# A change to a kernel

A Trainium2 kernel in raw Bass. Each change is traced through the code before it is run; then its result is given, and at the end why.

## The inputs

From the reference program:

~~~python
kernel_name = 'mk_gnn_preln_d4_gnn_r64_ed8ad7'
~~~

The reference program's inputs, by name, type and shape:

~~~text
x: float32 [50000, 256]
src: int32 [12500]
dst: int32 [12500]
edge_weight: float32 [12500]
L1_gnn_W: float32 [256, 256]
L1_gnn_b: float32 [256]
L1_gnn_W1: float32 [256, 256]
L1_gnn_b1: float32 [256]
L1_gnn_W2: float32 [256, 256]
L1_gnn_b2: float32 [256]
L2_gnn_W: float32 [256, 256]
L2_gnn_b: float32 [256]
L3_gnn_W0: float32 [256, 256]
L3_gnn_b0: float32 [256]
L3_gnn_g0: float32 [256]
L3_gnn_beta0: float32 [256]
L3_gnn_W1: float32 [256, 256]
L3_gnn_b1: float32 [256]
L3_gnn_g1: float32 [256]
L3_gnn_beta1: float32 [256]
~~~

## The kernel

This version passes the check below. Parts that the changes do not touch are left out, as marked.

~~~python
from contextlib import ExitStack
import numpy as np
import concourse.bass as bass
from concourse import mybir
P = 128
D = 256
NODES = 50000
EDGES = 12500
LO = 256
HI = 256
TILES = -(-EDGES // P)
EG = 14
EGROUPS = TILES // EG
NG = 12
NROWS = NG * P
# ... lines 16 to 21 stand in the diff
PAD_NODE = HI * LO - 1
NF = 8
N_START, N_LAST, N_DINV, N_DINV2, N_WINV, N_MEAN, N_LASTF = range(7)
RF = 8
R_SRC, R_DST, R_LAST, R_C1, R_C2, R_C3, R_SELF = range(7)
EPS = 1e-5
ALPHA = 0.2
# ... lines 29 to 34 left out
PHASES = [("edges1", EGROUPS), ("edges2", EGROUPS), ("edges3", EGROUPS), ("edges4", EGROUPS),
          ("nodes", NGROUPS)]
class Signal:
    def __init__(self, sem, before, per, step=1):
        self.sem, self.per, self.base, self.step = sem, dict(zip([p for p, _ in PHASES], per)), {}, step
        n = before
        for name, passes in PHASES:
# ... lines 42 to 44 left out
    def at(self, phase, i, k):
        return (i * self.per[phase] + (self.base[phase] + k + 1)) * self.step
    def all(self, phase):
        passes = dict(PHASES)[phase]
        return (self.base[phase] + self.per[phase] * passes) * self.step
def gnn_stack(nc, ins, out, scratch):
    x = ins["x"]
    node_tab, rec_sorted, rec_groups = scratch["node_tab"], scratch["rec_sorted"], scratch["rec_groups"]
    state, table = scratch["state"], scratch["table"]
    column = [scratch[f"column{k}"] for k in range(3)]
    with ExitStack() as ctx:
        def sb(name, shape, dt=F32):
            return ctx.enter_context(nc.sbuf_tensor(name, shape, dt))
        def sem(name):
            return ctx.enter_context(nc.semaphore(name))
        bank = [ctx.enter_context(nc.psum_tensor(f"bank{j}", [P, 512], F32)) for j in range(8)]
        banks = bank
        sum_bank, spread_bank = bank[5:7], bank[7]
# ... lines 63 to 87 left out
        b_sum = sb("b_sum", [P, D])
        g_last = sb("g_last", [P, 2, D])
        beta_last = sb("beta_last", [P, 2, D])
        none_row = sb("none_row", [1, 4 * D])
        rec_land = sb("rec_land", [P, EG * RF])
# ... lines 93 to 99 stand in the diff
        left = sb("left", [P, EG, D])
        turned = sb("turned", [P, EG, D])
        hidden = sb("hidden", [P, 2, EG, P])
        skip = sb("skip", [P, NG, D])
# ... lines 104 to 164 left out
        pre = sb("pre", [P, EG, D])
# ... lines 166 to 168 left out
            return got_flat[:, start:start + n].rearrange(shape, **sizes)
        got_e = at_got(0, EG * D, "p (t f) -> p t f", f=D)
# ... lines 171 to 176 stand in the diff
        tmp = pre[:, :, :].rearrange("p t f -> p (t f)")[:, 0:8 * LO].rearrange(
            "p (n c l) -> p n c l", n=4, c=2)
# ... lines 179 to 219 left out
        E, N = EP, NPAIR
        PRIME = 32
# ... lines 222 to 228 stand in the diff
        eps_added = S("eps_added", [2 * E, 2 * E, E, 2 * E, 4 * N])
        rstd_raw = S("rstd_raw", [0, E, 0, 0, N])
        rstd_ready = S("rstd_ready", [2 * E, 2 * E, E, 2 * E, 4 * N])
        normed = S("normed", [2 * E, 2 * E, E, 2 * E, 4 * N])
        plus_ready = S("plus_ready", [0, E, 0, E, 2 * N])
        turn_done = S("turn_done", [E, 2 * E, 0, 2 * E, 4 * N])
        turned_ready = S("turned_ready", [E, 2 * E, 0, 2 * E, 4 * N])
        hidden_done = S("hidden_done", [0, E, 0, 0, N])
# ... lines 237 to 252 stand in the diff
        moments_ready_l = S("moments_ready_l", [0, 0, 0, 0, N])
        eps_added_l = S("eps_added_l", [0, 0, 0, 0, N])
        rstd_ready_l = S("rstd_ready_l", [0, 0, 0, 0, N])
        normed_l = S("normed_l", [0, 0, 0, 0, N])
        gained = S("gained", [0, 0, 0, 0, N])
        shifted = S("shifted", [0, 0, 0, 0, N])
        silu_ready = S("silu_ready", [0, 0, 0, 0, N])
        out_ready = S("out_ready", [0, 0, 0, 0, N])
# ... lines 261 to 267 stand in the diff
        TURNED = {"edges1": 1, "edges2": 2, "edges3": 0, "edges4": 2, "nodes": 4}
        HIDDEN = {"edges2": 0, "nodes": 1}
# ... lines 270 to 275 stand in the diff
            stage, j = divmod(n, pairs(ph))
            plus = {"edges2": [0], "edges4": [0], "nodes": [1, 2]}.get(ph, [])
            if stage in plus:
                return plus_ready.sem, plus_ready.at(ph, i, plus.index(stage) * pairs(ph) + j)
            return normed.sem, normed.at(ph, i, n)
        def product_read(ph, i, k, back):
# ... lines 282 to 288 left out
            return signal.sem, signal.at(ph, i, index - back * signal.per[ph])
        block = ctx.enter_context(nc.Block())
        @block.sync
        def _(sp):
# ... lines 293 to 316 left out
            for name, to in (("L2_gnn_b", b_sum[:, :]), ("L3_gnn_g1", g_last[:, 0, :]), ("L3_gnn_g1", g_last[:, 1, :]),
                             ("L3_gnn_beta1", beta_last[:, 0, :]), ("L3_gnn_beta1", beta_last[:, 1, :])):
# ... lines 319 to 329 stand in the diff
                         node_rec[:, :, :, :].rearrange("p c l f -> p c (l f)")).then_inc(node_stored, 16)
# ... lines 331 to 334 left out
            sp.dma_start(rec_groups.rearrange("i p f -> p i f"),
                         rec_all[:, :, :].rearrange("p (i t) f -> p i (t f)", i=EGROUPS)).then_inc(rec_grouped, 16)
            sp.wait_ge(rec_grouped, 16)
# ... lines 338 to 392 stand in the diff
                load_nodes(row)
                sp.wait_ge(resid_ready.sem, resid_ready.at(ph, i, NPAIR - 1))
                load_rows(row)
            def store_nodes(i, row):
                sp.wait_ge(out_ready.sem, out_ready.at(ph, i, NPAIR - 1))
                sp.dma_start(out[bass.ds(row, NROWS), :].rearrange("(p t) f -> p t f", p=P),
                             pre[:, 0:NG, :]).then_inc(out_stored.sem, 16)
            sp.wait_ge(normed.sem, normed.all("edges4"))
            sp.wait_ge(gathered.sem, gathered.all("edges4"))
            sp.wait_ge(work_ready.sem, work_ready.all("edges4"))
# ... lines 403 to 410 left out
            store_nodes(NGROUPS - 2, (NGROUPS - 2) * NROWS)
# ... lines 412 to 419 stand in the diff
                pool.sem_inc(s.sem, PRIME)
# ... lines 421 to 463 left out
            def power(ph, i, n, own=None):
# ... lines 465 to 467 left out
                nc.gpsimd.tensor_tensor(var_eps[:, a:b], moments[:, a:b, 1], eps_w[:, a:b],
                                        ALU.add).then_inc(eps_added.sem, 1)
# ... lines 470 to 473 left out
                else:
                    nc.gpsimd.tensor_tensor(rstd[:, a:b], var_eps[:, a:b], minus_half[:, a:b],
                                            ALU.pow).then_inc(rstd_raw.sem, 1)
                    pool.wait_ge(rstd_raw.sem, rstd_raw.at(ph, i, n % pairs(ph)))
                    nc.gpsimd.tensor_tensor(rstd[:, a:b], rstd[:, a:b], own[:, a:b],
                                            ALU.mult).then_inc(rstd_ready.sem, 1)
            def gather_edges(ph, src, field, j):
                pool.sem_inc(pool_past, 1)
                for g in (2 * j, 2 * j + 1):
                    nc.gpsimd.indirect_dma_start(
                        rows[:, g, :] if ph == "edges1" else got_e[:, g, :], None, src,
# ... lines 485 to 501 stand in the diff
                            pool.wait_ge(plus_ready.sem, plus_ready.at(ph, i, j))
                        gather_edges(ph, src, field, j)
            for ph, field, src in (("edges1", R_DST, x), ("edges2", R_LAST, column[0]),
# ... lines 505 to 519 stand in the diff
                for g in (2 * j, 2 * j + 1):
                    nc.gpsimd.indirect_dma_start(
                        got[:, g, :], None, table,
                        bass.IndirectOffsetOnAxis(
                            ap=node_land[:, g * NF + N_LAST:g * NF + N_LAST + 1].bitcast(I32), axis=0),
                        bounds_check=NONE).then_inc(gathered.sem, 16)
            def nodes_slot(i, n, main, before):
                s, j = divmod(n, NPAIR)
                if main:
                    if s == 1:
                        if j == 0:
                            pool.wait_ge(work_ready.sem, work_ready.at(ph, i, 0))
# ... lines 532 to 543 left out
                if main and s == 0:
                    if before:
                        pool.wait_ge(pre_ready.sem, pre_ready.at(ph, i, j - NPAIR))
                    if j == 0:
                        pool.wait_ge(rec_loaded.sem, rec_loaded.at(ph, i, 0))
                    gather_nodes(j)
                m = pair_at(n, 3)
                if before and m is not None:
                    a, b = 2 * m, 2 * m + 2
                    pool.wait_ge(normed_l.sem, normed_l.at(ph, i, m - NPAIR))
                    nc.gpsimd.tensor_tensor(pre[:, a:b, :], pre[:, a:b, :], g_last[:, :, :],
                                            ALU.mult).then_inc(gained.sem, 1)
                    pool.wait_ge(gained.sem, gained.at(ph, i, m - NPAIR))
                    nc.gpsimd.tensor_tensor(pre[:, a:b, :], pre[:, a:b, :], beta_last[:, :, :],
                                            ALU.add).then_inc(shifted.sem, 1)
                if main and s == 1:
                    if j == 0:
                        pool.wait_ge(gathered.sem, gathered.at(ph, i, NG - 1))
                    pool.wait_ge(resid_ready.sem, resid_ready.at(ph, i, j))
# ... lines 563 to 569 stand in the diff
            with pool.Fori(1, NGROUPS) as i:
# ... lines 571 to 575 left out
        def _(act):
# ... lines 577 to 605 left out
            def evacuate(ph, i, n, func):
                a = 2 * (n % pairs(ph))
                ring = turn_ring(ph)
# ... lines 609 to 611 left out
            def evacuate_silu(ph, i, n):
                a = 2 * (n % pairs(ph))
                ring = turn_ring(ph)
# ... lines 615 to 621 left out
            def hide(ph, i, n):
                j = n % pairs(ph)
                ring = prod_ring(ph)
                act.wait_ge(hidden_done.sem, hidden_done.at(ph, i, j))
                for c in range(2):
                    done = nc.scalar.activation(
# ... lines 628 to 640 stand in the diff
                    if (ph, stage) in (("edges1", 0), ("edges2", 1), ("nodes", 0)):
                        evacuate(ph, i, n, ACT.Relu)
                    elif (ph, stage) in (("edges4", 1), ("nodes", 3)):
                        evacuate_silu(ph, i, n)
                    else:
                        evacuate(ph, i, n, ACT.Copy)
                if n >= 1 and HIDDEN.get(ph) == (n - 1) // pairs(ph):
                    hide(ph, i, n - 1)
            def nodes_slot(i, n, main, before):
                m = pair_at(n, 3)
                if before and m is not None:
                    act.wait_ge(shifted.sem, shifted.at("nodes", i, m - NPAIR))
                    nc.scalar.activation(pre[:, 2 * m:2 * m + 2, :], pre[:, 2 * m:2 * m + 2, :],
# ... lines 654 to 664 stand in the diff
                for n in range(SLOTS):
# ... lines 666 to 669 left out
        def _(pe):
# ... lines 671 to 741 left out
            def turn_pair(ph, i, n):
                ring = turn_ring(ph)
# ... lines 744 to 751 left out
            def spread_sources(ph, i, j):
                if j == 0:
                    pe.wait_ge(work_ready.sem, work_ready.at(ph, i, 0))
                pe.wait_ge(same_ready.sem, same_ready.at(ph, i, j - 1))
                for t in range(2):
                    last = turn(spread_bank[:, t * P:t * P + P],
                                rec_now[:, 2 * j + t, R_SRC:R_SRC + 1].to_broadcast([P, P]))
                last.then_inc(src_spread.sem, 1)
            def bank_free(ph, i, n):
                ring, steps = len(prod_ring(ph)), TURNED[ph] * pairs(ph)
                k = n % steps
                back = 1 if n < 0 else 0
# ... lines 764 to 769 left out
            def multiply(ph, i, n, weight, bias=None):
                k = n % (TURNED[ph] * pairs(ph))
                ring = prod_ring(ph)
# ... lines 773 to 783 left out
            def multiply_hidden(ph, i, n):
                a = 2 * (n % pairs(ph))
                ring = prod_ring(ph)
# ... lines 787 to 796 left out
            def multiply_head(ph, i, n):
                j = n % pairs(ph)
                ring = prod_ring(ph)
                pe.wait_ge(hidden_ready.sem, hidden_ready.at(ph, i, j))
                for t in range(2):
                    o = ring[n % len(ring)][:, t * D:t * D + D]
                    for c in range(2):
# ... lines 804 to 821 stand in the diff
            def product_of(ph, i, n):
                weight = WEIGHTS[ph][(n // pairs(ph)) % len(WEIGHTS[ph])]
                if weight is None:
                    multiply_hidden(ph, i, n)
# ... lines 826 to 845 stand in the diff
            with pe.Fori(1, NGROUPS) as i:
# ... lines 847 to 850 left out
        def _(dve):
# ... lines 852 to 865 left out
            v.memset(ones_w[:, :], 1.0)
# ... lines 867 to 873 stand in the diff
            v.memset(node_rec[:, :, :, :], 0.0)
# ... lines 875 to 1038 left out
            def source(ph, n):
                n %= MEASURED[ph] * pairs(ph)
                stage, j = divmod(n, pairs(ph))
                ring = prod_ring(ph)
# ... lines 1043 to 1053 left out
            def add(ph, i, n):
                stage, j = divmod(n, pairs(ph))
                a, b = 2 * j, 2 * j + 2
                ring = prod_ring(ph)
                k = n - pairs(ph)
# ... lines 1059 to 1070 stand in the diff
                    dve.wait_ge(skip_ready.sem, skip_ready.at(ph, i, j))
                    dve.wait_ge(product.sem, product.at(ph, i, k))
                    v.tensor_tensor(resid3[:, a:b, :], from_bank, skip[:, a:b, :],
                                    ALU.add).then_inc(resid_ready.sem, 1)
            def measure(ph, i, n):
                stage, j = divmod(n, pairs(ph))
                if (ph, stage) in (("edges1", 1), ("edges2", 1), ("edges3", 0), ("nodes", 1)):
                    dve.wait_ge(resid_ready.sem, resid_ready.at(ph, i, j))
                if (ph, stage) == ("nodes", 2):
                    dve.wait_ge(resid_ready.sem, resid_ready.at(ph, i, NPAIR + j))
                if (ph, stage) in (("edges4", 1), ("nodes", 3)):
                    dve.wait_ge(product.sem, product.at(ph, i, n - pairs(ph)))
                for g, rows_ in source(ph, n):
                    last = v.bn_stats(stats[:, g, :], rows_)
                last.then_inc(stats_done.sem, 1)
            def aggregate(ph, i, n):
                dve.wait_ge(stats_done.sem, stats_done.at(ph, i, n))
                dve.sem_inc(dve_past, 1)
                for g, _ in source(ph, n):
# ... lines 1090 to 1097 stand in the diff
                                           rstd[:, g:g + 1], ALU.subtract, ALU.mult)
                last.then_inc(normed.sem, 1)
            def relu_plus(ph, i, n, gathered_rows):
                stage, j = divmod(n, pairs(ph))
                a, b = 2 * j, 2 * j + 2
# ... lines 1103 to 1122 stand in the diff
                dve.wait_ge(src_spread.sem, src_spread.at(ph, i, j))
                for t in range(2):
# ... lines 1125 to 1183 stand in the diff
                if main and n == 0:
                    dve.wait_ge(rec_loaded.sem, rec_loaded.at(ph, i, 0))
                    v.tensor_copy(node_now[:, :, :].rearrange("p t f -> p (t f)"),
                                  node_land[:, :]).then_inc(work_ready.sem, 1)
                if before and s == 0:
                    a, b, k = 2 * j, 2 * j + 2, 3 * NPAIR + j
                    ring = prod_ring(ph)
                    if j == 0:
                        dve.wait_ge(out_stored.sem, out_stored.at(ph, i, -2))
                    dve.wait_ge(product.sem, product.at(ph, i, k - SLOTS))
                    v.tensor_tensor(pre[:, a:b, :], ring[k % len(ring)][:, :].rearrange("p (t f) -> p t f", f=D),
                                    got[:, a:b, 3 * D:4 * D], ALU.add).then_inc(pre_ready.sem, 1)
                m = pair_at(n, 6)
                if before and m is not None:
                    a, b = 2 * m, 2 * m + 2
                    dve.wait_ge(silu_ready.sem, silu_ready.at(ph, i, m - NPAIR))
                    v.tensor_tensor(pre[:, a:b, :], resid3[:, a:b, :], pre[:, a:b, :],
                                    ALU.add).then_inc(out_ready.sem, 1)
# ... lines 1202 to 1204 left out
                if before and m is not None:
                    dve.wait_ge(pre_ready.sem, pre_ready.at(ph, i, m - NPAIR))
                    for g in (2 * m, 2 * m + 1):
                        last = v.bn_stats(stats_l[:, g, :], pre[:, g, :])
# ... lines 1209 to 1215 stand in the diff
                if main:
                    aggregate(ph, i, n)
# ... lines 1218 to 1223 left out
                if main and 1 <= n and (n - 1) // NPAIR in (1, 2):
                    if n - 1 == NPAIR:
                        dve.wait_ge(gathered.sem, gathered.at(ph, i, NG - 1))
                    relu_plus(ph, i, n - 1, got[:, :, 0:D] if (n - 1) // NPAIR == 1 else got[:, :, 2 * D:3 * D])
                m = pair_at(n, 2)
                if before and m is not None:
                    dve.wait_ge(rstd_ready_l.sem, rstd_ready_l.at(ph, i, m - NPAIR))
                    for g in (2 * m, 2 * m + 1):
# ... lines 1232 to 1238 stand in the diff
            with dve.Fori(1, NGROUPS) as i:
# ... lines 1240 to 1244 left out
        "L2_gnn_W", "L2_gnn_b", "L3_gnn_W0", "L3_gnn_b0", "L3_gnn_g0", "L3_gnn_beta0", "L3_gnn_W1", "L3_gnn_b1",
        "L3_gnn_g1", "L3_gnn_beta1"]
# ... lines 1247 to 1253 stand in the diff
    from concourse.bass_utils import run_bass_kernel_spmd as _run
# ... lines 1255 to 1261 left out
    scratch = {n: nc.dram_tensor(n, shape, dt).ap() for n, (shape, dt) in _SCRATCH.items()}
# ... lines 1263 to 1265 left out
~~~

## The check

Each version is built for the chip and then run in the instruction-level simulator with its race detector on. The run must end, and the outputs must be finite and agree with the reference within bounds. A version can fail by a data race, a semaphore race, a deadlock, NaN or inf, wrong values, a read of memory that it has not written, or a refusal by the build. The simulator fills memory that was never written with NaN and refuses most reads of bytes that still belong to an earlier tile.

## Change 1, to the kernel above

~~~diff
--- before.py
+++ after.py
@@ -16,6 +16,8 @@
 NGROUPS = -(-NODES // NROWS)
 LAST = NODES - NROWS
 EP, NPAIR = EG // 2, NG // 2
+HALF = 2 * ((EP + 1) // 2)
+HALVES = [(0, HALF), (HALF, EG)]
 BG = 7
 BGROUPS = TILES // BG
 NONE = TILES * P
@@ -93,7 +95,7 @@
         rec_now = sb("rec_now", [P, EG, RF])
         node_land = sb("node_land", [P, NG * NF])
         node_now = sb("node_now", [P, NG, NF])
-        src_before = sb("src_before", [P, 1])
+        rec_before = sb("rec_before", [P, EG, RF])
         rows = sb("rows", [P, EG, D])
         resid = sb("resid", [P, EG, D])
         resid3 = sb("resid3", [P, NG, D])
@@ -171,6 +173,8 @@
         sums = at_got(EG * D, EG * D, "p (t f) -> p t f", f=D)
         same = at_got(2 * EG * D, EG * P, "p (t f) -> p t f", f=P)
         goes_on = at_got(2 * EG * D + EG * P, EG * P, "p (t f) -> p t f", f=P)
+        def message(g):
+            return skip[:, g, :] if g < NG else resid3[:, g - NG, :]
         node_rec = at_got(0, 2 * LO * NF, "p (c l f) -> p c l f", c=2, l=LO)
         w_in = hidden[:, :, :, :].rearrange("p c t r -> p (c t r)")[:, 0:8 * D].rearrange(
             "p (w c n) -> p w c n", w=4, c=2)
@@ -222,7 +226,7 @@
         S = lambda name, per, before=PRIME, step=1: Signal(sem(name), before, per, step)
         rec_loaded = S("rec_loaded", [1, 1, 1, 1, 1], 0, 16)
         work_ready = S("work_ready", [1, 1, 1, 1, 1])
-        rows_loaded = S("rows_loaded", [0, 1, 1, 1, 1], 0, 16)
+        rows_loaded = [S("rows_loaded", [0, 1, 1, 1, 1], 0, 16), S("rows_loaded_rest", [0, 1, 1, 1, 0], 0, 16)]
         gathered = S("gathered", [EG, EG, EG, EG, NG], 0, 16)
         stats_done = S("stats_done", [2 * E, 2 * E, E, 2 * E, 4 * N])
         moments_ready = S("moments_ready", [2 * E, 2 * E, E, 2 * E, 4 * N])
@@ -237,16 +241,16 @@
         hidden_ready = S("hidden_ready", [0, E, 0, 0, N])
         product = S("product", [E, 2 * E, 0, 2 * E, 4 * N])
         resid_ready = S("resid_ready", [E, E, E, 0, 2 * N])
-        resid_stored = S("resid_stored", [1, 1, 1, 0, 0], 1, 16)
+        resid_stored = [S(f"resid_stored{r}", [1, 1, 1, 0, 0], 1, 16) for r in ("", "_rest")]
         src_spread = S("src_spread", [E, E, E, E, 0])
         same_ready = S("same_ready", [E, E, E, E, 0])
-        src_kept = S("src_kept", [1, 1, 1, 1, 0])
+        rec_kept = S("rec_kept", [1, 1, 1, 1, 0])
         message_ready = S("message_ready", [E, E, E, E, 0])
         summed = S("summed", [EG, EG, EG, EG, 0])
         sums_copied = S("sums_copied", [EG, EG, EG, EG, 0])
         biased = S("biased", [0, E, 0, 0, 0])
         leaky_ready = S("leaky_ready", [0, E, 0, 0, 0])
-        table_stored = S("table_stored", [2, 2, 2, 1, 0], 4, 16)
+        table_stored = [S("table_stored", [2, 2, 2, 1, 0], 4, 16), S("table_stored_rest", [2, 2, 2, 1, 0], 1, 16)]
         skip_ready = S("skip_ready", [0, 0, 0, 0, N])
         pre_ready = S("pre_ready", [0, 0, 0, 0, N])
         stats_done_l = S("stats_done_l", [0, 0, 0, 0, N])
@@ -261,7 +265,7 @@
         out_stored = S("out_stored", [0, 0, 0, 0, 1], 1, 16)
         primed = [work_ready, stats_done, moments_ready, eps_added, rstd_raw, rstd_ready, normed, plus_ready,
                   turn_done, turned_ready, hidden_done, hidden_ready, product, resid_ready,
-                  src_spread, same_ready, src_kept, message_ready, summed, sums_copied, biased, leaky_ready,
+                  src_spread, same_ready, rec_kept, message_ready, summed, sums_copied, biased, leaky_ready,
                   skip_ready, pre_ready, stats_done_l, moments_ready_l, eps_added_l, rstd_ready_l, normed_l,
                   gained, shifted, silu_ready, out_ready]
         MEASURED = {"edges1": 2, "edges2": 2, "edges3": 1, "edges4": 2, "nodes": 4}
@@ -270,6 +274,11 @@
         SLOTS = 4 * NPAIR
         def pair_at(n, k):
             return (n - k) // 2 if n >= k and (n - k) % 2 == 0 and (n - k) // 2 < NPAIR else None
+        def steps(ph):
+            return MEASURED[ph] * pairs(ph)
+        def compare_slot(ph, j):
+            return min(j + 1, EP - 1) if ph == "edges3" else j + COMPARE_AFTER
+        COMPARE_AFTER, MESSAGE_AFTER = 5, 6
         def pairs(ph):
             return NPAIR if ph == "nodes" else EP
         def rows_to_turn(ph, i, n):
@@ -319,11 +328,11 @@
                 sp.dma_start(to, ins[name].rearrange("(a n) -> a n", a=1)
                              .to_broadcast([P, D])).then_inc(s_ld, 16)
             sp.wait_ge(s_dve, DVE_NONE_ROW)
-            sp.dma_start(table[NONE:NONE + 1, :], none_row[:, :]).then_inc(table_stored.sem, 16)
+            sp.dma_start(table[NONE:NONE + 1, :], none_row[:, :]).then_inc(table_stored[0].sem, 16)
             for k in range(3):
                 sp.dma_start(column[k][NONE:NONE + 1, :],
-                             none_row[:, k * D:(k + 1) * D]).then_inc(table_stored.sem, 16)
-            for n, s in enumerate((resid_stored, out_stored)):
+                             none_row[:, k * D:(k + 1) * D]).then_inc(table_stored[0].sem, 16)
+            for n, s in enumerate((*resid_stored, table_stored[1], out_stored)):
                 sp.dma_start(scratch["begin"][n:n + 1, :], none_row[:, 0:D]).then_inc(s.sem, 16)
             sp.wait_ge(s_dve, DVE_NODE_REC)
             sp.dma_start(node_tab.rearrange("(c p l) f -> p c (l f)", c=2, p=P),
@@ -338,55 +347,66 @@
             def load_rec(ph, i):
                 sp.dma_start(rec_land[:, :], rec_groups[bass.ds(i, 1), :, :]
                              .rearrange("a p f -> (a p) f")).then_inc(rec_loaded.sem, 16)
-            def load_state(ph, i):
-                sp.dma_start(rows[:, 0:EG, :], state[bass.ds(i, 1), :, :, :]
-                             .rearrange("a p t f -> (a p) t f")).then_inc(rows_loaded.sem, 16)
-            def store_edges(ph, i):
+            def load_state(ph, i, h):
+                a, b = HALVES[h]
+                sp.dma_start(rows[:, a:b, :], state[bass.ds(i, 1), :, a:b, :]
+                             .rearrange("a p t f -> (a p) t f")).then_inc(rows_loaded[h].sem, 16)
+            def store_state(ph, i, h):
+                a, b = HALVES[h]
+                sp.dma_start(state[bass.ds(i, 1), :, a:b, :].rearrange("a p t f -> (a p) t f"),
+                             resid[:, a:b, :]).then_inc(resid_stored[h].sem, 16)
+            def store_table(ph, i, h):
+                a, b = HALVES[h]
                 k = int(ph[-1]) - 1
-                if ph != "edges4":
-                    sp.wait_ge(resid_ready.sem, resid_ready.at(ph, i, EP - 1))
-                    sp.dma_start(state[bass.ds(i, 1), :, :, :].rearrange("a p t f -> (a p) t f"),
-                                 resid[:, 0:EG, :]).then_inc(resid_stored.sem, 16)
                 if ph == "edges2":
-                    sp.wait_ge(leaky_ready.sem, leaky_ready.at(ph, i, EP - 1))
+                    sp.wait_ge(leaky_ready.sem, leaky_ready.at(ph, i, b // 2 - 1))
                 else:
-                    sp.wait_ge(sums_copied.sem, sums_copied.at(ph, i, EG - 1))
+                    sp.wait_ge(sums_copied.sem, sums_copied.at(ph, i, b - 1))
                 what = pre if ph == "edges2" else sums
-                sp.dma_start(table[bass.ds(i * (EG * P), EG * P), k * D:(k + 1) * D]
-                             .rearrange("(t p) f -> p t f", p=P), what[:, 0:EG, :]).then_inc(table_stored.sem, 16)
+                at = bass.ds(i * (EG * P) + a * P, (b - a) * P)
+                sp.dma_start(table[at, k * D:(k + 1) * D].rearrange("(t p) f -> p t f", p=P),
+                             what[:, a:b, :]).then_inc(table_stored[h].sem, 16)
                 if k < 3:
-                    sp.dma_start(column[k][bass.ds(i * (EG * P), EG * P), :]
-                                 .rearrange("(t p) f -> p t f", p=P), what[:, 0:EG, :]).then_inc(table_stored.sem, 16)
-            def load_next(ph, i):
-                sp.wait_ge(work_ready.sem, work_ready.at(ph, i, 0))
-                sp.wait_ge(gathered.sem, gathered.at(ph, i, EG - 1))
-                load_rec(ph, i + 1)
-                if ph != "edges1":
-                    if ph == "edges4":
-                        sp.wait_ge(normed.sem, normed.at(ph, i, EP - 1))
+                    sp.dma_start(column[k][at, :].rearrange("(t p) f -> p t f", p=P),
+                                 what[:, a:b, :]).then_inc(table_stored[h].sem, 16)
+            def edges_pass(ph, i, before, more):
+                if more:
+                    sp.wait_ge(work_ready.sem, work_ready.at(ph, i, 0))
+                    sp.wait_ge(gathered.sem, gathered.at(ph, i, EG - 1))
+                    load_rec(ph, i + 1)
+                for h in range(2):
+                    if before:
+                        store_table(ph, i - 1, h)
+                    if ph != "edges4":
+                        sp.wait_ge(resid_ready.sem, resid_ready.at(ph, i, HALVES[h][1] // 2 - 1))
+                        store_state(ph, i, h)
                     else:
-                        sp.wait_ge(resid_ready.sem, resid_ready.at(ph, i, EP - 1))
-                    load_state(ph, i + 1)
+                        sp.wait_ge(normed.sem, normed.at(ph, i, HALVES[h][1] // 2 - 1))
+                    if more and ph != "edges1":
+                        load_state(ph, i + 1, h)
             for n, (ph, passes) in enumerate(PHASES[:-1]):
                 if n:
                     before = PHASES[n - 1][0]
                     sp.wait_ge(gathered.sem, gathered.all(before))
                     sp.wait_ge(work_ready.sem, work_ready.all(before))
                 load_rec(ph, 0)
-                if n:
-                    sp.wait_ge(resid_stored.sem, resid_stored.all(before))
-                    load_state(ph, 0)
-                with sp.Fori(0, passes - 1) as i:
-                    load_next(ph, i)
-                    store_edges(ph, i)
-                store_edges(ph, passes - 1)
+                for h in range(2):
+                    if n:
+                        sp.wait_ge(resid_stored[h].sem, resid_stored[h].all(before))
+                        load_state(ph, 0, h)
+                edges_pass(ph, 0, False, True)
+                with sp.Fori(1, passes - 1) as i:
+                    edges_pass(ph, i, True, True)
+                edges_pass(ph, passes - 1, True, False)
+                for h in range(2):
+                    store_table(ph, passes - 1, h)
             ph = "nodes"
             def load_nodes(row):
                 sp.dma_start(node_land[:, :], node_tab[bass.ds(row, NROWS), :]
                              .rearrange("(p t) f -> p (t f)", p=P)).then_inc(rec_loaded.sem, 16)
             def load_rows(row):
                 sp.dma_start(rows[:, 0:NG, :], x[bass.ds(row, NROWS), :]
-                             .rearrange("(p t) f -> p t f", p=P)).then_inc(rows_loaded.sem, 16)
+                             .rearrange("(p t) f -> p t f", p=P)).then_inc(rows_loaded[0].sem, 16)
             def next_nodes(i, row):
                 sp.wait_ge(work_ready.sem, work_ready.at(ph, i, 0))
                 sp.wait_ge(gathered.sem, gathered.at(ph, i, NG - 1))
@@ -412,8 +432,9 @@
             sp.wait_ge(out_stored.sem, out_stored.at(ph, NGROUPS - 2, 0))
             store_nodes(NGROUPS - 1, LAST)
             sp.wait_ge(out_stored.sem, out_stored.all(ph))
-            sp.wait_ge(table_stored.sem, table_stored.all("edges4"))
-            sp.wait_ge(resid_stored.sem, resid_stored.all("edges3"))
+            for h in range(2):
+                sp.wait_ge(table_stored[h].sem, table_stored[h].all("edges4"))
+                sp.wait_ge(resid_stored[h].sem, resid_stored[h].all("edges3"))
         @block.gpsimd
         def _(pool):
             for s in primed:
@@ -485,17 +506,18 @@
                         bass.IndirectOffsetOnAxis(
                             ap=rec_land[:, g * RF + field:g * RF + field + 1].bitcast(I32), axis=0),
                         bounds_check=src.shape[0] - 1).then_inc(gathered.sem, 16)
-            def edges_pass(ph, src, field, i, last):
-                for n in range(MEASURED[ph] * EP):
+            def edges_pass(ph, src, field, i, more):
+                for n in range(steps(ph)):
                     if ph == "edges2" and n < EP:
                         if n == 0:
                             pool.wait_ge(work_ready.sem, work_ready.at(ph, i, 0))
                         power(ph, i, n, rec_now[:, :, R_SELF])
                     else:
                         power(ph, i, n)
-                if not last:
-                    pool.wait_ge(rec_loaded.sem, rec_loaded.at(ph, i + 1, 0))
-                    for j in range(EP):
+                    if more and n >= steps(ph) - EP:
+                        j = n - (steps(ph) - EP)
+                        if j == 0:
+                            pool.wait_ge(rec_loaded.sem, rec_loaded.at(ph, i + 1, 0))
                         if ph in ("edges1", "edges3"):
                             pool.wait_ge(resid_ready.sem, resid_ready.at(ph, i, j))
                         else:
@@ -505,15 +527,16 @@
                                    ("edges3", R_LAST, column[1]), ("edges4", R_LAST, column[2])):
                 if ph != "edges1":
                     before = f"edges{int(ph[-1]) - 1}"
-                    pool.wait_ge(table_stored.sem, table_stored.all(before))
+                    for h in range(2):
+                        pool.wait_ge(table_stored[h].sem, table_stored[h].all(before))
                     pool.wait_ge(plus_ready.sem, plus_ready.all(before))
                     pool.wait_ge(resid_ready.sem, resid_ready.all(before))
                 pool.wait_ge(rec_loaded.sem, rec_loaded.at(ph, 0, 0))
                 for j in range(EP):
                     gather_edges(ph, src, field, j)
                 with pool.Fori(0, EGROUPS - 1) as i:
-                    edges_pass(ph, src, field, i, False)
-                edges_pass(ph, src, field, EGROUPS - 1, True)
+                    edges_pass(ph, src, field, i, True)
+                edges_pass(ph, src, field, EGROUPS - 1, False)
             ph = "nodes"
             def gather_nodes(j):
                 pool.sem_inc(pool_past, 1)
@@ -563,7 +586,8 @@
                     nc.gpsimd.tensor_tensor(skip[:, 2 * j:2 * j + 2, :], resid[:, 2 * j:2 * j + 2, :],
                                             got[:, 2 * j:2 * j + 2, D:2 * D],
                                             ALU.add).then_inc(skip_ready.sem, 1)
-            pool.wait_ge(table_stored.sem, table_stored.all("edges4"))
+            for h in range(2):
+                pool.wait_ge(table_stored[h].sem, table_stored[h].all("edges4"))
             pool.wait_ge(plus_ready.sem, plus_ready.all("edges4"))
             for n in range(SLOTS):
                 nodes_slot(0, n, True, False)
@@ -628,13 +652,14 @@
                         hidden[:, c, 2 * j:2 * j + 2, :], ring[n % len(ring)][:, c * D:c * D + D]
                         .rearrange("p (t r) -> p t r", r=P), ACT.Relu, bias=b_gcn[:, c:c + 1])
                 done.then_inc(hidden_ready.sem, 1)
-            def copy_sums(ph, i):
+            def copy_sums(ph, i, g):
                 if ph == "edges2":
-                    act.wait_ge(leaky_ready.sem, leaky_ready.at(ph, i, -1))
-                act.wait_ge(table_stored.sem, table_stored.at(ph, i, -1))
-                for g in range(EG):
-                    act.wait_ge(summed.sem, summed.at(ph, i, g))
-                    nc.scalar.copy(sums[:, g, :], sum_bank[g % 2][:, 0:D]).then_inc(sums_copied.sem, 1)
+                    act.wait_ge(leaky_ready.sem, leaky_ready.at(ph, i, g // 2 - EP))
+                else:
+                    h = g // HALF
+                    act.wait_ge(table_stored[h].sem, table_stored[h].at(ph, i, -1))
+                act.wait_ge(summed.sem, summed.at(ph, i, g))
+                nc.scalar.copy(sums[:, g, :], sum_bank[g % 2][:, 0:D]).then_inc(sums_copied.sem, 1)
             def act_slot(ph, i, n):
                 stage = n // pairs(ph)
                 if n < TURNED[ph] * pairs(ph):
@@ -654,11 +679,19 @@
                                          ACT.Silu).then_inc(silu_ready.sem, 1)
                 if main:
                     act_slot("nodes", i, n)
+            def edges_pass(ph, i, main, before):
+                for n in range(max(TURNED[ph] * EP + 1, EP)):
+                    if before and n < EP:
+                        copy_sums(ph, i - 1, 2 * n)
+                    if main:
+                        act_slot(ph, i, n)
+                    if before and n < EP:
+                        copy_sums(ph, i - 1, 2 * n + 1)
             for ph, passes in PHASES[:-1]:
-                with act.Fori(0, passes) as i:
-                    for n in range(TURNED[ph] * EP + 1):
-                        act_slot(ph, i, n)
-                    copy_sums(ph, i)
+                edges_pass(ph, 0, True, False)
+                with act.Fori(1, passes) as i:
+                    edges_pass(ph, i, True, True)
+                edges_pass(ph, passes, False, True)
             for n in range(SLOTS):
                 nodes_slot(0, n, True, False)
             with act.Fori(1, NGROUPS) as i:
@@ -804,18 +837,15 @@
                         pe.matmul(o, hidden[:, c, 2 * j + t, :], W_head[:, c, :], start=(c == 0), stop=False)
                     last = pe.matmul(o, ones_b[:, :], b_rows[:, 0, :], start=False, stop=True)
                 last.then_inc(product.sem, 1)
-            def add_up(ph, i):
-                def within(g):
-                    pe.wait_ge(message_ready.sem, message_ready.at(ph, i, g // 2))
-                    pe.wait_ge(sums_copied.sem, sums_copied.at(ph, i, g - 2 if g >= 2 else -1))
-                    pe.matmul(sum_bank[g % 2][:, 0:D], same[:, g, :], left[:, g, :], start=True, stop=False)
-                within(0)
-                for g in range(EG):
-                    if g + 1 < EG:
-                        within(g + 1)
-                    pe.wait_ge(sums_copied.sem, sums_copied.at(ph, i, g - 1))
-                    pe.matmul(sum_bank[g % 2][:, 0:D], goes_on[:, g, :], sums[:, (g - 1) % EG, :],
-                              start=False, stop=True).then_inc(summed.sem, 1)
+            def add_within(ph, i, g):
+                pe.wait_ge(message_ready.sem, message_ready.at(ph, i, g // 2))
+                pe.wait_ge(same_ready.sem, same_ready.at(ph, i, g // 2))
+                pe.wait_ge(sums_copied.sem, sums_copied.at(ph, i, g - 2))
+                pe.matmul(sum_bank[g % 2][:, 0:D], same[:, g, :], message(g), start=True, stop=False)
+            def add_carried(ph, i, g):
+                pe.wait_ge(sums_copied.sem, sums_copied.at(ph, i, g - 1))
+                pe.matmul(sum_bank[g % 2][:, 0:D], goes_on[:, g, :], sums[:, (g - 1) % EG, :],
+                          start=False, stop=True).then_inc(summed.sem, 1)
             WEIGHTS = {"edges1": [(W_mask, None)], "edges2": [None, (W_sum, None)], "edges3": [],
                        "edges4": [(W_av0, 1), (W_av1, None)],
                        "nodes": [(W_mask, None), None, (W_av0, 1), (W_av1, 2)]}
@@ -826,20 +856,31 @@
                 else:
                     multiply(ph, i, n, *weight)
             def pe_slot(ph, i, n, before):
-                if ph != "nodes" and n < EP:
-                    spread_sources(ph, i, n)
                 if n < TURNED[ph] * pairs(ph):
                     turn_pair(ph, i, n)
                 if n >= 2 and HIDDEN.get(ph) == (n - 2) // pairs(ph):
                     multiply_head(ph, i, n - 2)
                 if 1 <= n <= TURNED[ph] * pairs(ph) or before:
                     product_of(ph, i, n - 1)
+            def edges_pass(ph, i, main, before):
+                for n in range(max(TURNED[ph] * EP, EP)):
+                    if main and n < EP:
+                        spread_sources(ph, i, n)
+                    if before and n < EP:
+                        add_within(ph, i - 1, 2 * n)
+                        add_carried(ph, i - 1, 2 * n)
+                        add_within(ph, i - 1, 2 * n + 1)
+                    if main:
+                        pe_slot(ph, i, n, False)
+                    if before and n < EP:
+                        add_carried(ph, i - 1, 2 * n + 1)
+                if main and TURNED[ph]:
+                    pe_slot(ph, i, TURNED[ph] * EP, False)
             for ph, passes in PHASES[:-1]:
-                with pe.Fori(0, passes) as i:
-                    for n in range(max(TURNED[ph] * EP + 1, EP)):
-                        pe_slot(ph, i, n, False)
-                    pe.wait_ge(same_ready.sem, same_ready.at(ph, i, EP - 1))
-                    add_up(ph, i)
+                edges_pass(ph, 0, True, False)
+                with pe.Fori(1, passes) as i:
+                    edges_pass(ph, i, True, True)
+                edges_pass(ph, passes, False, True)
             pe.wait_ge(sums_copied.sem, sums_copied.all("edges4"))
             for n in range(SLOTS):
                 pe_slot("nodes", 0, n, False)
@@ -867,7 +908,6 @@
             v.memset(minus_half[:, :], -0.5)
             v.memset(eps_w[:, :], EPS)
             v.memset(half_w[:, :, :], -0.5)
-            v.memset(src_before[:, :], -1.0)
             v.memset(sums[:, EG - 1, :], 0.0)
             v.memset(W_mask[:, :, :], 0.0)
             v.memset(counts[:, :, :], 0.0)
@@ -1059,12 +1099,14 @@
                 from_bank = ring[k % len(ring)][:, :].rearrange("p (t f) -> p t f", f=D)
                 if (ph, stage) in (("edges1", 1), ("edges2", 1), ("nodes", 1)):
                     if ph != "nodes":
-                        dve.wait_ge(resid_stored.sem, resid_stored.at(ph, i, -1))
+                        h = a // HALF
+                        dve.wait_ge(resid_stored[h].sem, resid_stored[h].at(ph, i, -1))
                     dve.wait_ge(product.sem, product.at(ph, i, k))
                     v.tensor_tensor(resid[:, a:b, :], from_bank, rows[:, a:b, :],
                                     ALU.add).then_inc(resid_ready.sem, 1)
                 if (ph, stage) == ("edges3", 0):
-                    dve.wait_ge(resid_stored.sem, resid_stored.at(ph, i, -1))
+                    h = a // HALF
+                    dve.wait_ge(resid_stored[h].sem, resid_stored[h].at(ph, i, -1))
                     v.tensor_tensor(resid[:, a:b, :], rows[:, a:b, :], got_e[:, a:b, :],
                                     ALU.add).then_inc(resid_ready.sem, 1)
                 if (ph, stage) == ("nodes", 2):
@@ -1090,8 +1132,6 @@
                     last = v.bn_aggr(moments[:, g, :], stats[:, g, :])
                 last.then_inc(moments_ready.sem, 1)
             def normalise(ph, i, n):
-                if ph != "nodes" and n < EP:
-                    dve.wait_ge(summed.sem, summed.at(ph, i, 2 * n + 1 - EG))
                 dve.wait_ge(rstd_ready.sem, rstd_ready.at(ph, i, n))
                 for g, rows_ in source(ph, n):
                     last = v.tensor_scalar(left[:, g, :], rows_, moments[:, g, 0:1],
@@ -1103,20 +1143,24 @@
                 dve.wait_ge(normed.sem, normed.at(ph, i, n))
                 v.scalar_tensor_tensor(left[:, a:b, :], left[:, a:b, :], 0.0, gathered_rows[:, a:b, :],
                                        ALU.max, ALU.add).then_inc(plus_ready.sem, 1)
-            def relu_message(ph, i, n, coef):
+            def message_free(ph, i, j, back):
+                dve.wait_ge(summed.sem, summed.at(ph, i, 2 * j + 1 - EG * (1 + back)))
+            def relu_message(ph, i, n, record, back):
+                message_free(ph, i, n % EP, back)
                 dve.wait_ge(normed.sem, normed.at(ph, i, n))
                 for g, _ in source(ph, n):
-                    last = v.tensor_scalar(left[:, g, :], left[:, g, :], 0.0, rec_now[:, g, coef:coef + 1],
+                    last = v.tensor_scalar(message(g), left[:, g, :], 0.0, record[:, g, COEF[ph]:COEF[ph] + 1],
                                            ALU.max, ALU.mult)
                 last.then_inc(message_ready.sem, 1)
-            def product_message(ph, i, j, coef):
+            def product_message(ph, i, j, record, back):
                 ring = prod_ring(ph)
                 k = EP + j
-                dve.wait_ge(product.sem, product.at(ph, i, k))
+                message_free(ph, i, j, back)
+                dve.wait_ge(product.sem, product.at(ph, i, k - back * steps(ph)))
                 for t in range(2):
                     g = 2 * j + t
-                    last = v.tensor_scalar(left[:, g, :], ring[k % len(ring)][:, t * D:t * D + D],
-                                           rec_now[:, g, coef:coef + 1], None, ALU.mult)
+                    last = v.tensor_scalar(message(g), ring[k % len(ring)][:, t * D:t * D + D],
+                                           record[:, g, COEF[ph]:COEF[ph] + 1], None, ALU.mult)
                 last.then_inc(message_ready.sem, 1)
             def compare_sources(ph, i, j):
                 dve.wait_ge(summed.sem, summed.at(ph, i, 2 * j + 1 - EG))
@@ -1125,59 +1169,73 @@
                     g = 2 * j + t
                     spread = spread_bank[:, t * P:t * P + P]
                     v.tensor_scalar(same[:, g, :], spread, rec_now[:, g, R_SRC:R_SRC + 1], None, ALU.is_equal)
-                    before = rec_now[:, g - 1, R_SRC:R_SRC + 1] if g else src_before[:, :]
+                    before = (rec_now if g else rec_before)[:, (g - 1) % EG, R_SRC:R_SRC + 1]
                     last = v.tensor_scalar(goes_on[:, g, :], spread, before, is_last[:, :],
                                            ALU.is_equal, ALU.mult)
                 last.then_inc(same_ready.sem, 1)
             COEF = {"edges1": R_C1, "edges2": R_C2, "edges3": R_C3, "edges4": R_C3}
-            COMPARE_AFTER, MESSAGE_AFTER = 5, 6
-            def edges_slot(ph, i, n):
-                steps = MEASURED[ph] * EP
-                if n < steps:
-                    add(ph, i, n)
-                    measure(ph, i, n)
-                if 1 <= n <= steps:
-                    normalise(ph, i, n - 1)
-                if n < steps:
-                    aggregate(ph, i, n)
-                if 1 <= n <= steps:
-                    if ph in ("edges2", "edges4") and n - 1 < EP:
-                        relu_plus(ph, i, n - 1, got_e)
-                    if (ph, (n - 1) // EP) in (("edges1", 1), ("edges3", 0)):
-                        relu_message(ph, i, n - 1, COEF[ph])
-                if 0 <= n - COMPARE_AFTER < EP:
-                    compare_sources(ph, i, n - COMPARE_AFTER)
-                if ph in ("edges2", "edges4") and 0 <= n - EP - MESSAGE_AFTER < EP:
-                    product_message(ph, i, n - EP - MESSAGE_AFTER, COEF[ph])
-            for ph, passes in PHASES[:-1]:
-                if ph != "edges1":
-                    dve.wait_ge(src_kept.sem, src_kept.all(f"edges{int(ph[-1]) - 1}"))
-                    v.memset(src_before[:, :], -1.0)
-                with dve.Fori(0, passes) as i:
-                    dve.wait_ge(src_kept.sem, src_kept.at(ph, i, -1))
+            def edges_slot(ph, i, n, main, before):
+                if n == 0:
+                    if before:
+                        kept = v.tensor_copy(rec_before[:, :, :].rearrange("p t f -> p (t f)"),
+                                             rec_now[:, :, :].rearrange("p t f -> p (t f)"))
+                    else:
+                        dve.wait_ge(message_ready.sem, message_ready.at(ph, i, -1))
+                        kept = v.memset(rec_before[:, :, :], -1.0)
+                if n == 0 and main:
+                    kept.then_inc(rec_kept.sem, 1)
+                    dve.wait_ge(rec_kept.sem, rec_kept.at(ph, i, 0))
                     dve.wait_ge(rec_loaded.sem, rec_loaded.at(ph, i, 0))
                     v.tensor_copy(rec_now[:, :, :].rearrange("p t f -> p (t f)"),
                                   rec_land[:, :]).then_inc(work_ready.sem, 1)
-                    dve.wait_ge(work_ready.sem, work_ready.at(ph, i, 0))
-                    if ph != "edges1":
-                        dve.wait_ge(rows_loaded.sem, rows_loaded.at(ph, i, 0))
                     dve.wait_ge(gathered.sem, gathered.at(ph, i, EG - 1))
-                    for n in range(2 * EP + MESSAGE_AFTER):
-                        edges_slot(ph, i, n)
-                    if ph == "edges2":
-                        dve.wait_ge(table_stored.sem, table_stored.at(ph, i, -1))
-                        for j in range(EP):
-                            for g in (2 * j, 2 * j + 1):
-                                dve.wait_ge(sums_copied.sem, sums_copied.at(ph, i, g))
-                                last = v.tensor_tensor(pre[:, g, :], sums[:, g, :], b_sum[:, :], ALU.add)
-                            last.then_inc(biased.sem, 1)
-                        for j in range(EP):
-                            a, b = 2 * j, 2 * j + 2
-                            dve.wait_ge(biased.sem, biased.at(ph, i, j))
-                            v.scalar_tensor_tensor(pre[:, a:b, :], pre[:, a:b, :], ALPHA, pre[:, a:b, :],
-                                                   ALU.mult, ALU.max).then_inc(leaky_ready.sem, 1)
-                    dve.wait_ge(same_ready.sem, same_ready.at(ph, i, EP - 1))
-                    v.tensor_copy(src_before[:, :], rec_now[:, EG - 1, R_SRC:R_SRC + 1]).then_inc(src_kept.sem, 1)
+                if main and ph != "edges1" and n < EP:
+                    h = 2 * n // HALF
+                    dve.wait_ge(rows_loaded[h].sem, rows_loaded[h].at(ph, i, 0))
+                if main:
+                    add(ph, i, n)
+                    measure(ph, i, n)
+                if n > 0 and main or n == 0 and before:
+                    normalise(ph, i, n - 1)
+                if main:
+                    aggregate(ph, i, n)
+                if ph in ("edges2", "edges4"):
+                    if main and 1 <= n <= EP:
+                        relu_plus(ph, i, n - 1, got_e)
+                    if main and n >= EP + MESSAGE_AFTER:
+                        product_message(ph, i, n - EP - MESSAGE_AFTER, rec_now, 0)
+                    j = n + steps(ph) - EP - MESSAGE_AFTER
+                    if before and j < EP:
+                        product_message(ph, i, j, rec_before, 1)
+                elif main and n - 1 >= steps(ph) - EP:
+                    relu_message(ph, i, n - 1, rec_now, 0)
+                elif before and n == 0:
+                    relu_message(ph, i, -1, rec_before, 1)
+                for j in range(EP):
+                    if main and compare_slot(ph, j) == n:
+                        compare_sources(ph, i, j)
+                j = n - 5
+                if ph == "edges2" and before and 0 <= j < EP:
+                    h = 2 * j // HALF
+                    dve.wait_ge(table_stored[h].sem, table_stored[h].at(ph, i - 1, -1))
+                    for g in (2 * j, 2 * j + 1):
+                        dve.wait_ge(sums_copied.sem, sums_copied.at(ph, i, g - EG))
+                        last = v.tensor_tensor(pre[:, g, :], sums[:, g, :], b_sum[:, :], ALU.add)
+                    last.then_inc(biased.sem, 1)
+                j = n - 6
+                if ph == "edges2" and before and 0 <= j < EP:
+                    a, b = 2 * j, 2 * j + 2
+                    dve.wait_ge(biased.sem, biased.at(ph, i, j - EP))
+                    v.scalar_tensor_tensor(pre[:, a:b, :], pre[:, a:b, :], ALPHA, pre[:, a:b, :],
+                                           ALU.mult, ALU.max).then_inc(leaky_ready.sem, 1)
+            for ph, passes in PHASES[:-1]:
+                for n in range(steps(ph)):
+                    edges_slot(ph, 0, n, True, False)
+                with dve.Fori(1, passes) as i:
+                    for n in range(steps(ph)):
+                        edges_slot(ph, i, n, True, True)
+                for n in range(steps(ph)):
+                    edges_slot(ph, passes, n, False, True)
             ph = "nodes"
             def nodes_slot(i, n, main, before):
                 s, j = divmod(n, NPAIR)
@@ -1209,7 +1267,7 @@
                     last.then_inc(stats_done_l.sem, 1)
                 if main:
                     if n == 0:
-                        dve.wait_ge(rows_loaded.sem, rows_loaded.at(ph, i, 0))
+                        dve.wait_ge(rows_loaded[0].sem, rows_loaded[0].at(ph, i, 0))
                     measure(ph, i, n)
                 if n > 0 and main or n == 0 and before:
                     normalise(ph, i, n - 1)
@@ -1232,7 +1290,8 @@
                         last = v.tensor_scalar(pre[:, g, :], pre[:, g, :], moments_l[:, g, 0:1],
                                                rstd_l[:, g:g + 1], ALU.subtract, ALU.mult)
                     last.then_inc(normed_l.sem, 1)
-            dve.wait_ge(table_stored.sem, table_stored.all("edges4"))
+            for h in range(2):
+                dve.wait_ge(table_stored[h].sem, table_stored[h].all("edges4"))
             dve.wait_ge(summed.sem, summed.all("edges4"))
             for n in range(SLOTS):
                 nodes_slot(0, n, True, False)
@@ -1247,7 +1306,7 @@
 _SCRATCH = {"node_tab": ((HI * LO, NF), F32), "rec_sorted": ((TILES * P, RF), F32),
             "rec_groups": ((EGROUPS, P, EG * RF), F32), "state": ((EGROUPS, P, EG, D), F32),
             "table": ((TILES * P + 1, 4 * D), F32), "column0": ((TILES * P + 1, D), F32), "column1": ((TILES * P + 1, D), F32),
-            "column2": ((TILES * P + 1, D), F32), "begin": ((2, D), F32)}
+            "column2": ((TILES * P + 1, D), F32), "begin": ((4, D), F32)}
 def kernel(**inputs):
     import numpy as _np
     import concourse.bacc as _bacc
~~~

### Trace

1. The hunks, in order.
 - Constants: `HALF = 2 * ((7 + 1) // 2)` = 8, so `HALVES` = (0, 8), (8, 14).
 - Buffers: `src_before` [P,1] becomes `rec_before` [P,14,8]; `message(g)` is `skip[g]` for g < 12, else `resid3[0..1]`.
 - Signals: `rows_loaded`, `resid_stored`, `table_stored` become pairs; `src_kept` becomes `rec_kept`.
 - Helpers: `steps`, `compare_slot`.
 - SP: half loads and stores, with table stores one pass late; `begin` grows to 4 rows.
 - Pool: gathers are interleaved with `power`; waits cover both halves.
 - ACT: `copy_sums` for one g, one pass late. PE: `add_within` and `add_carried`, one pass late.
 - DVE: new `edges_slot` with `main`/`before`, a prologue, a `Fori` and a drain; the `summed` wait in `normalise` and the `work_ready` wait go away.

2. Priming counts. `table_stored[0]` gets one `table` row and three `column` rows, 4 DMAs, matching `before` = 4. `(*resid_stored, table_stored[1], out_stored)` makes four one-row DMAs into `begin[0..3]`, each matching `before` = 1, and `begin` is `(4, D)`. `rec_before` adds 112 fp32 per partition, 448 bytes less 4; growth is small. Closed.

3. SP halves. Half 0 ends at pair 3 and half 1 at pair 6: `resid_ready.at(ph, i, HALVES[h][1] // 2 - 1)`. The DVE side uses `h = a // HALF`: pairs 0..3 give 0, pairs 4..6 give 1. `load_state(ph, i + 1, h)` overwrites `rows` after `resid_ready` (edges2, edges3) or `normed` (edges4), which follow the last reads of that half. `add` on `resid` waits `resid_stored[h].at(ph, i, -1)`. The halves agree.

4. Message storage. Can DVE overwrite a message PE still reads? `message_free` waits `summed.at(ph, i, 2 * j + 1 - EG * (1 + back))`: back 0 means the same pair one pass earlier; back 1, called in pass i for pass i-1, means pass i-2. Both are the previous user of the slot. In the nodes phase, DVE waits `summed.all("edges4")` before `resid3`, and Pool waits `table_stored[h].all("edges4")` before `skip`, which lies behind all copies and sums. Closed.

5. `left` without the `summed` wait. In edges2, PE turns `left` pair j at step 7+j; pass i+1 rewrites it in `normalise(j)` at slot j+1. `product_message` for j runs at slot j-1 of that pass (j = n + 14 - 7 - 6 = n + 1) and waits `product` 7+j, which needs the turn. Pair 0 is consumed at slot 13. In edges1 the message reads `left` on DVE before the next write, and that write waits `rstd_ready`, whose moments come from DVE instructions issued after the message. Closed.

6. Does the PE/ACT/DVE schedule deadlock? Edges2, middle pass: PE slot 1 needs `same_ready(0)`, given at DVE slot 5. DVE slot 7+j needs the head product of j, made at PE slot j+2, behind `same_ready(j+1)` at DVE slot j+6. That is earlier. Compare 6 at slot 11 needs `summed` 13, from PE slot 6, which needs message 6 (DVE slot 5), `same_ready(5)` (slot 10) and ACT's copy of 12, the first action in ACT slot 6. Biased pair 6 follows in slot 11 and needs copy 13 at the end of ACT slot 6. No cycle. In edges3, compare slots are 1,2,3,4,5,6,6; message j at slot j+1 needs PE slot j, which needs `same_ready(j-1)` at DVE slot j. No cycle. The body of `bank_free` is left out, so its waits remain unproved.

7. ACT's edges2 `copy_sums` drops its `table_stored` wait. Could pass 0 overwrite `sums` while the edges1 table DMA reads it? Its `summed` depends on edges2 messages, hence on `gathered`, and Pool waits `table_stored[h].all(before)` before the first gather. Ordered. Later edges2 stores read `pre`, protected by `table_stored[h].at(ph, i - 1, -1)`.

8. `rec_now` without DVE's own `work_ready` wait. `compare_sources` waits `src_spread`, and PE waited `work_ready`. Edges3 reads `rec_now` in `relu_message` at slot 1 before its compare; slot 0's `measure` waits `resid_ready`, an increment of a later DVE instruction than the copy. The passing code already relies on the last of two instructions covering both. Closed.

9. `rec_before` in the main loop. At n = 0, `kept = v.tensor_copy(rec_before..., rec_now...)`, then `kept.then_inc(rec_kept.sem, 1)` and `dve.wait_ge(rec_kept.sem, rec_kept.at(ph, i, 0))`. This orders both the overwrite of `rec_now` and every later read of `rec_before`. But both lines stand under `if n == 0 and main:`.

10. The drain: `edges_slot(ph, passes, n, False, True)`. At n = 0 the tensor_copy into `rec_before` is issued with no increment and no wait. What orders the first reader?
 - Edges1 and edges3: `normalise(-1)` increments `normed` after the copy, and `relu_message` waits `normed.at(ph, i, n)` with n = -1, exactly that increment. Ordered.
 - Edges2: after the copy, `normalise(ph, passes, -1)` waits `rstd_ready` of the last pass's step 13, whose moments came from slot 13, before the copy. It writes `left` and increments `normed`, but DVE waits for no such count. Then j = 0 + 14 - 7 - 6 = 1 and `product_message(ph, passes, 1, rec_before, 1)` runs.
 - Its waits are `summed.at(ph, passes, 3 - 28)`, two passes old, and `product.at(ph, passes, 8 - 14)`, product 8 of the last main pass, fed by `left` pair 1 normalised at slot 9. Neither depends on the copy.
 - It then reads `record[:, g, COEF[ph]:COEF[ph] + 1]`, that is `rec_before[:, 2..3, R_C2]`, as a pointer scalar.

11. Does program order on DVE suffice? The Trainium skill's VectorE page says the drain between instructions does not make a same-engine read-after-write safe, and that a semaphore is how AWS's compiler treats it. The page also measured that one intervening DVE op removes the stale read; here two `normalise` instructions intervene, so the value would likely be right. A race detector goes by ordering, though, and the kernel itself waits on its own semaphores for such dependencies (`stats_done`, `normed`, `biased`). No wait orders this pair. Edges4 has the same hole.

12. The remaining transition: the next phase's prologue waits `message_ready.at(ph, i, -1)` before `v.memset(rec_before, -1.0)`, covering earlier readers. `rec_kept` counts one per main pass, matching `per` = 1. These close.

13. Weighing: schedules, counts and half boundaries hold in the printed lines. The one fault met is the unordered `rec_before` copy and scalar read in the edges2 drain, present on every schedule because no wait between them reaches the copy. The forecast is a data race reported there; the doubt is whether the detector accepts the intervening instructions.

Verdict before the run: it fails with a data race (chance of passing: 22 in 100).

### Result

The version failed with a data race.

~~~text
RaceCondition: Single-core race (core 0)
READ(rec_before) without proper synchronization with prior op WRITE(rec_before) which is DVE instruction #3564, but this READ is only synchronized with DVE instructions through #3561.
Prior Instruction I-8835 : DVE TensorCopy out=[dt.float32@rec_before_set:[[112, 128], [1, 112]]] in=[dt.float32@rec_now_set:[[112, 128], [1, 112]]] 
Current Instruction I-8841 : DVE TensorScalarPtr wait:S[product]>=174 out=[dt.float32@skip_set+512:[[3072, 128], [1, 256]]] in=[dt.float32@bank4_set:[[512, 128], [1, 256]], dt.float32@rec_before_set+20:[[112, 128], [1, 1]]] op0=AluOpType.mult reverse0=False op1=AluOpType.bypass reverse1=False apply_transpose=False is_tensor_scalar_addr=False is_scalar_tensor_tensor=False is_tensor_tensor_scan=False negate_second_output=False 
~~~

## Trying a fix

Step 10 found it: WRITE #3564 is the drain's unsignalled `rec_before` copy; I-8841 reads element 20, 2 * 8 + `R_C2`, for message 2 at `skip_set+512`. Its waits cover DVE only through #3561. Edges4 has the same gap. Reading the unchanged `rec_now` removes the copy.

~~~diff
--- before.py
+++ after.py
@@ -1176,5 +1176,5 @@
             COEF = {"edges1": R_C1, "edges2": R_C2, "edges3": R_C3, "edges4": R_C3}
             def edges_slot(ph, i, n, main, before):
-                if n == 0:
+                if n == 0 and main:
                     if before:
                         kept = v.tensor_copy(rec_before[:, :, :].rearrange("p t f -> p (t f)"),
@@ -1207,9 +1207,9 @@
                     j = n + steps(ph) - EP - MESSAGE_AFTER
                     if before and j < EP:
-                        product_message(ph, i, j, rec_before, 1)
+                        product_message(ph, i, j, rec_before if main else rec_now, 1)
                 elif main and n - 1 >= steps(ph) - EP:
                     relu_message(ph, i, n - 1, rec_now, 0)
                 elif before and n == 0:
-                    relu_message(ph, i, -1, rec_before, 1)
+                    relu_message(ph, i, -1, rec_before if main else rec_now, 1)
                 for j in range(EP):
                     if main and compare_slot(ph, j) == n:
~~~

The drain loads no new records, so `rec_now` still holds the last pass's values, whose write was ordered by `src_spread`. The next prologue waits for all `message_ready` increments and then `rec_kept` before overwriting `rec_now`, so the new reads are protected. No semaphore count or buffer size changes. The remaining risk is a second fault in edges3, edges4 or nodes that the early stop hid, especially around the left-out `bank_free` waits. Chance of passing: 77 in 100.

The patched version passed the check.

The run confirms that the race is gone and that no fault behind it fails the check; it was not run on a chip. The patch cures the fault: the drain no longer writes `rec_before`, so its readers need no new wait. It gives up no overlap, and every main pass still writes `rec_before` (the first by memset, the others by the copy) and waits on `rec_kept`. The forecast's doubt about later phases and the left-out `bank_free` did not come true. The edges4 part was not tested alone.

## Why change 1 failed

The message shows that DVE program order alone does not order a write and a read; a wait that reaches the write, or an explicit drain between the two, is needed. Before the change, the messages read `rec_now` behind DVE's own `work_ready` wait, and `src_kept` covered the carried value. In its cases, the Trainium skill's VectorE page measured that one intervening DVE op removes the stale read; here two `normalise` instructions intervene, so probably only the checker objects; not run on a chip.

The trace in hindsight. The trace's forecast was right, by the right cause. Step 10 decided it by listing the first reader's waits in edges1, edges3 and edges2; step 11's statement on edges4 follows from the same lines, though the run stopped in edges2 before reaching it. Step 13's doubt is settled: the detector does not accept two intervening instructions as ordering. Recounted, 448 bytes, four `begin` rows, j = 1 and compare slots 1,2,3,4,5,6,6 hold. Step 6 left the unprinted `bank_free` open; the pass of the patched version shows no deadlock there.

To carry over. When a loop is split into prologue, body and drain under `main`/`before` flags, list for each write kept in the drain which waits its first reader has in each phase, and check that one of them reaches the write. That can be the write's own increment and wait, or, as in edges1 and edges3 here, a wait on the increment of a later instruction of the same engine.
